# First expert's gating moved from VectorE to ScalarE and GpSimd, and the initial score-stack loads split into query and key halves

A Trainium2 kernel in raw Bass, reviewed for correctness before it was run.

## The reference

~~~python
import numpy as np
import jax
import jax.numpy as jnp
def _softmax(x, axis=-1):
    return jax.nn.softmax(x, axis=axis)
def _gelu(x):
    return jax.nn.gelu(x, approximate=True)
def _silu(x):
    return jax.nn.silu(x)
def _sigmoid(x):
    return jax.nn.sigmoid(x)
def _layernorm(x, axis=-1, eps=1e-05):
    m = jnp.mean(x, axis=axis, keepdims=True)
    v = jnp.var(x, axis=axis, keepdims=True)
    return (x - m) / jnp.sqrt(v + eps)
def _scatter_add(tgt, idx, src, axis=0):
    return tgt.at[idx].add(src)
def _segment_sum(src, seg, n):
    return jax.ops.segment_sum(src, seg, n)
kernel_name = 'mk_prb_d1_jaxref_r8_3ff0d7'
def setup_inputs(seed: int=0):
    np.random.seed(seed)
    _w = jnp.asarray
    def _L0_attn_setup():
        import jax, jax.numpy as jnp
        import numpy as np
        D_MODEL = 128
        N_HEADS = 16
        N_GROUPS = 4
        D_HEAD = D_MODEL // N_HEADS
        HPG = N_HEADS // N_GROUPS
        B, T = (2, 256)
        def _rope(x):
            t, d = (x.shape[2], x.shape[3])
            pos = jnp.arange(t, dtype=jnp.float32)[:, None]
            freq = jnp.exp(-(jnp.arange(0, d, 2, dtype=jnp.float32) / d) * jnp.log(jnp.float32(10000.0)))
            angle = pos * freq
            cos, sin = (jnp.cos(angle), jnp.sin(angle))
            xe, xo = (x[..., ::2], x[..., 1::2])
            re = xe * cos - xo * sin
            ro = xe * sin + xo * cos
            return jnp.stack([re, ro], axis=-1).reshape(x.shape)
        key = jax.random.key(seed)
        ks = jax.random.split(key, 10)
        s = 0.02
        return {'x': jax.random.normal(ks[0], (B, T, D_MODEL), dtype=jnp.float32), 'Wq': jax.random.normal(ks[1], (D_MODEL, D_MODEL), dtype=jnp.float32) * s, 'bq': jax.random.normal(ks[2], (D_MODEL,), dtype=jnp.float32) * s, 'Wk': jax.random.normal(ks[3], (D_MODEL, N_GROUPS * D_HEAD), dtype=jnp.float32) * s, 'bk': jax.random.normal(ks[4], (N_GROUPS * D_HEAD,), dtype=jnp.float32) * s, 'Wv': jax.random.normal(ks[5], (D_MODEL, N_GROUPS * D_HEAD), dtype=jnp.float32) * s, 'bv': jax.random.normal(ks[6], (N_GROUPS * D_HEAD,), dtype=jnp.float32) * s, 'Wo': jax.random.normal(ks[7], (D_MODEL, D_MODEL), dtype=jnp.float32) * s, 'bo': jax.random.normal(ks[8], (D_MODEL,), dtype=jnp.float32) * s}
    _L0_attn_in = _L0_attn_setup()
    def _L0_ffn_setup():
        import jax, jax.numpy as jnp
        import numpy as np
        B, S, H, DFF, E, K = (2, 256, 128, 256, 8, 2)
        def _moe(x, Wg, W1, b1, W2, b2, W3, b3):
            Bm, Sm, Hm = x.shape
            xt = x.reshape(-1, Hm)
            gout = xt @ Wg.T
            topv, topi = jax.lax.top_k(gout, K)
            w = jax.nn.softmax(topv, axis=-1)
            comb = jnp.einsum('tke,tk->te', jax.nn.one_hot(topi, E, dtype=x.dtype), w)
            g = jnp.einsum('th,efh->etf', xt, W1) + b1[:, None, :]
            v = jnp.einsum('th,efh->etf', xt, W2) + b2[:, None, :]
            h = jax.nn.silu(g) * v
            eo = jnp.einsum('etf,ehf->eth', h, W3) + b3[:, None, :]
            out = jnp.einsum('eth,te->th', eo, comb)
            return out.reshape(Bm, Sm, Hm)
        key = jax.random.key(seed)
        ks = jax.random.split(key, 8)
        sc_h = 1.0 / np.sqrt(H)
        sc_f = 1.0 / np.sqrt(DFF)
        x = jax.random.normal(ks[0], (B, S, H), dtype=jnp.float32)
        Wg = jax.random.uniform(ks[1], (E, H), jnp.float32, -sc_h, sc_h)
        W1 = jax.random.uniform(ks[2], (E, DFF, H), jnp.float32, -sc_h, sc_h)
        b1 = jax.random.uniform(ks[3], (E, DFF), jnp.float32, -sc_h, sc_h)
        W2 = jax.random.uniform(ks[4], (E, DFF, H), jnp.float32, -sc_h, sc_h)
        b2 = jax.random.uniform(ks[5], (E, DFF), jnp.float32, -sc_h, sc_h)
        W3 = jax.random.uniform(ks[6], (E, H, DFF), jnp.float32, -sc_f, sc_f)
        b3 = jax.random.uniform(ks[7], (E, H), jnp.float32, -sc_f, sc_f)
        return {'x': x, 'Wg': Wg, 'W1': W1, 'b1': b1, 'W2': W2, 'b2': b2, 'W3': W3, 'b3': b3}
    _L0_ffn_in = _L0_ffn_setup()
    _d = {'L0_attn_x': _L0_attn_in['x'], 'L0_attn_Wq': _L0_attn_in['Wq'], 'L0_attn_bq': _L0_attn_in['bq'], 'L0_attn_Wk': _L0_attn_in['Wk'], 'L0_attn_bk': _L0_attn_in['bk'], 'L0_attn_Wv': _L0_attn_in['Wv'], 'L0_attn_bv': _L0_attn_in['bv'], 'L0_attn_Wo': _L0_attn_in['Wo'], 'L0_attn_bo': _L0_attn_in['bo'], 'L0_ffn_Wg': _L0_ffn_in['Wg'], 'L0_ffn_W1': _L0_ffn_in['W1'], 'L0_ffn_b1': _L0_ffn_in['b1'], 'L0_ffn_W2': _L0_ffn_in['W2'], 'L0_ffn_b2': _L0_ffn_in['b2'], 'L0_ffn_W3': _L0_ffn_in['W3'], 'L0_ffn_b3': _L0_ffn_in['b3']}
    _x0 = _d['L0_attn_x']
    _d['L0_attn_x'] = jax.random.normal(jax.random.fold_in(jax.random.key(seed), 1), (2, 1024, 128), dtype=_x0.dtype)
    del _x0
    return _d
def reference(L0_attn_x, L0_attn_Wq, L0_attn_bq, L0_attn_Wk, L0_attn_bk, L0_attn_Wv, L0_attn_bv, L0_attn_Wo, L0_attn_bo, L0_ffn_Wg, L0_ffn_W1, L0_ffn_b1, L0_ffn_W2, L0_ffn_b2, L0_ffn_W3, L0_ffn_b3):
    def _L0_attn_ref(x, Wq, bq, Wk, bk, Wv, bv, Wo, bo):
        import jax, jax.numpy as jnp
        import numpy as np
        D_MODEL = 128
        N_HEADS = 16
        N_GROUPS = 4
        D_HEAD = D_MODEL // N_HEADS
        HPG = N_HEADS // N_GROUPS
        B, T = (2, 256)
        def _rope(x):
            t, d = (x.shape[2], x.shape[3])
            pos = jnp.arange(t, dtype=jnp.float32)[:, None]
            freq = jnp.exp(-(jnp.arange(0, d, 2, dtype=jnp.float32) / d) * jnp.log(jnp.float32(10000.0)))
            angle = pos * freq
            cos, sin = (jnp.cos(angle), jnp.sin(angle))
            xe, xo = (x[..., ::2], x[..., 1::2])
            re = xe * cos - xo * sin
            ro = xe * sin + xo * cos
            return jnp.stack([re, ro], axis=-1).reshape(x.shape)
        b, t, _ = x.shape
        q = (x @ Wq + bq).reshape(b, t, N_HEADS, D_HEAD).transpose(0, 2, 1, 3)
        k = (x @ Wk + bk).reshape(b, t, N_GROUPS, D_HEAD).transpose(0, 2, 1, 3)
        v = (x @ Wv + bv).reshape(b, t, N_GROUPS, D_HEAD).transpose(0, 2, 1, 3)
        k = jnp.repeat(k, HPG, axis=1)
        v = jnp.repeat(v, HPG, axis=1)
        q = _rope(q)
        k = _rope(k)
        scale = jnp.float32(np.sqrt(D_HEAD))
        scores = jnp.einsum('bhtd,bhsd->bhts', q, k) / scale
        causal = jnp.tril(jnp.ones((t, t), dtype=bool))
        scores = jnp.where(causal, scores, -jnp.inf)
        probs = jax.nn.softmax(scores, axis=-1)
        attn = jnp.einsum('bhts,bhsd->bhtd', probs, v)
        out = attn.transpose(0, 2, 1, 3).reshape(b, t, N_HEADS * D_HEAD)
        return out @ Wo + bo
    def _L0_ffn_ref(x, Wg, W1, b1, W2, b2, W3, b3):
        import jax, jax.numpy as jnp
        import numpy as np
        B, S, H, DFF, E, K = (2, 256, 128, 256, 8, 2)
        def _moe(x, Wg, W1, b1, W2, b2, W3, b3):
            Bm, Sm, Hm = x.shape
            xt = x.reshape(-1, Hm)
            gout = xt @ Wg.T
            topv, topi = jax.lax.top_k(gout, K)
            w = jax.nn.softmax(topv, axis=-1)
            comb = jnp.einsum('tke,tk->te', jax.nn.one_hot(topi, E, dtype=x.dtype), w)
            g = jnp.einsum('th,efh->etf', xt, W1) + b1[:, None, :]
            v = jnp.einsum('th,efh->etf', xt, W2) + b2[:, None, :]
            h = jax.nn.silu(g) * v
            eo = jnp.einsum('etf,ehf->eth', h, W3) + b3[:, None, :]
            out = jnp.einsum('eth,te->th', eo, comb)
            return out.reshape(Bm, Sm, Hm)
        return _moe(x, Wg, W1, b1, W2, b2, W3, b3)
    x = L0_attn_x
    xn = _layernorm(x, axis=-1)
    x = x + _L0_attn_ref(xn, L0_attn_Wq, L0_attn_bq, L0_attn_Wk, L0_attn_bk, L0_attn_Wv, L0_attn_bv, L0_attn_Wo, L0_attn_bo) + _L0_ffn_ref(xn, L0_ffn_Wg, L0_ffn_W1, L0_ffn_b1, L0_ffn_W2, L0_ffn_b2, L0_ffn_W3, L0_ffn_b3)
    return x
_drawn_inputs = setup_inputs
def setup_inputs(seed=0):
    import zlib
    import numpy as np
    out = dict(_drawn_inputs(seed))
    spreads = {}
    factors = {'L0_attn_Wq': 8.0,
     'L0_attn_bq': 8.0,
     'L0_attn_Wk': 8.0,
     'L0_attn_bk': 8.0,
     'L0_attn_Wv': 8.0,
     'L0_attn_bv': 8.0,
     'L0_attn_Wo': 8.0,
     'L0_attn_bo': 2.709,
     'L0_ffn_b1': 8.0,
     'L0_ffn_b2': 8.0,
     'L0_ffn_b3': 4.187}
    for name, (base, spread) in spreads.items():
        noise = np.random.default_rng([zlib.crc32(name.encode()), seed]).standard_normal(out[name].shape)
        drawn = base * np.exp(spread * noise) if base else spread * noise
        out[name] = jnp.asarray(drawn.astype(out[name].dtype))
    for name, factor in factors.items():
        out[name] = (out[name] * factor).astype(out[name].dtype)
    return out
~~~

## The kernel before

This version passed the check below.

Parts that the change does not touch are left out, as marked.

~~~python
from contextlib import ExitStack
import concourse.bass as bass
from concourse import mybir
ALU = mybir.AluOpType
ACT = mybir.ActivationFunctionType
F32 = mybir.dt.float32
F32R = mybir.dt.float32r
BF16 = mybir.dt.bfloat16
AX_X = mybir.AxisListType.X
P = 128
B, T, D = 2, 1024, 128
HEADS, GROUPS, DH = 16, 4, 8
HPG = HEADS // GROUPS
E, DFF = 8, 256
TB = T // P
NTB = B * TB
NG = B * GROUPS
EPS = 1e-5
MASKED = -1e30
PARTS = 3
M_ROW = PARTS * PARTS * DH
PACK = {}
# ... lines 23 to 27 left out
PACK_N = _at
CONST = {}
# ... lines 30 to 34 left out
CONST_N = _at
CONST_FIRST = CONST["cosq"][0]
UNITS = 36
STEPS = 10
STEP_PARTS = [
# ... lines 40 to 50 left out
P_UNITS = []
STEP_LAST_UNIT = []
STEP_OF_UNIT = []
for _s, _parts in enumerate(STEP_PARTS):
# ... lines 55 to 68 left out
    STEP_LAST_UNIT.append(len(P_UNITS) - 1)
assert len(P_UNITS) == UNITS
HAS_DIAGONAL = [any(t0 == j * P for j, t0, n in parts) for parts in STEP_PARTS]
MASKS = sum(HAS_DIAGONAL)
S_UNITS = []
for _h in range(HPG):
# ... lines 75 to 79 left out
    S_UNITS.append([(_h, 1, 0, 256, 0), (_h, 5, 512, 256, 256)])
assert len(S_UNITS) == UNITS
RING_PER_GROUP = UNITS + 3
CHUNKS = 8
CHUNK = B * T // CHUNKS
POSITIONS = 40
PV_AT = {5: 0, 9: 1, 11: 2, 15: 3, 19: 4, 22: 5, 26: 6, 30: 7, 33: 8, 35: 9}
EVAC_AT = {12: 0, 36: 1}
OT_AT = {14: 0, 38: 1}
M_AT = 33
MOE_ITEMS = []
for _c in range(CHUNKS):
    MOE_ITEMS += [(_c, "up0"), (_c, "up1")] + ([(_c - 1, "down")] if _c else [])
MOE_ITEMS.append((CHUNKS - 1, "down"))
MOE_INDEX = {_item: _i for _i, _item in enumerate(MOE_ITEMS)}
def _spread(first, last, n):
    at = {}
    span = last - first + 1
    for i in range(n):
        at.setdefault(first + i * span // n, []).append(i)
    return at
S_AT = _spread(3, 31, UNITS)
P_AT = _spread(0, 33, UNITS)
MOE_AT = {}
for _i, _item in enumerate(MOE_ITEMS):
    MOE_AT.setdefault(min((_i * 8 + 2) // 5, 36) if _i < 23 else 38, []).append(_item)
H_LATER = 1
FIRST_SPAN = UNITS + 8
FIRST_MOE_AT = {_p: [MOE_ITEMS[_i] for _i in _which] for _p, _which in _spread(0, FIRST_SPAN - 2, len(MOE_ITEMS)).items()}
FIRST_TURN_AT = UNITS + 1
FIRST_UP_LATER, FIRST_DOWN_LATER = 1, 1
Q1_PART_AT = (6, 10, 14)
COMB_AT = (18, 20, 22, 24)
def up_count(c, f):
    return 2 * c + f + 1
TAIL_AT = {1: [("turn", 0, 0)], 4: [("turn", 0, 1)], 7: [("project", 0, 0)], 10: [("project", 0, 1)],
           20: [("turn", 1, 0)], 24: [("project", 1, 0)]}
TAIL_END = [("turn", 1, 1), ("project", 1, 1)]
TAIL_INDEX = {}
_i = 0
for _p in range(POSITIONS):
    for _w in TAIL_AT.get(_p, []) + ([("outputs", 1, OT_AT[_p])] if _p in OT_AT else []):
        TAIL_INDEX[_w] = _i
        _i += 1
# ... lines 124 to 126 left out
def attention_and_experts(nc, x, pack, const, wa, wd, zrow, out):
    q_dram = nc.dram_tensor("q_parts", (NG, PARTS, DH, HPG * T), BF16).ap()
    k_dram = nc.dram_tensor("k_parts", (NG, PARTS, DH, T), BF16).ap()
    with ExitStack() as ctx:
        def sb(name, shape, dt=F32):
            return ctx.enter_context(nc.sbuf_tensor(name, shape, dt))
        def sem(name):
            return ctx.enter_context(nc.semaphore(name))
# ... lines 135 to 149 left out
        k_part = sb("k_part", [P, PARTS, 512], BF16)
        qs = sb("qs", [P, 2, HPG * T], BF16)
        ks = sb("ks", [P, 2, T], BF16)
        vt = sb("vt", [P, NG, TB, 32])
# ... lines 154 to 181 left out
        bank = [ctx.enter_context(nc.psum_tensor(f"bank{i}", [P, 512], F32)) for i in range(8)]
# ... lines 183 to 210 left out
        part_due = sem("part_due")
        part_done = sem("part_done")
        q_stored = [sem(f"q_stored{b}") for b in range(B)]
        q_first = sem("q_first")
        k_stored = [sem(f"k_stored{b}") for b in range(B)]
        gate_due = sem("gate_due")
# ... lines 217 to 223 left out
        own = sem("own")
        stack_loaded = sem("stack_loaded")
        v_loaded = sem("v_loaded")
        w_loaded = [sem(f"w_loaded{par}") for par in range(2)]
        w_split = sem("w_split")
        comb_copied = sem("comb_copied")
        m_loaded = sem("m_loaded")
        minus_loaded = sem("minus_loaded")
        p_full = sem("p_full")
        exp_done = sem("exp_done")
        mask_done = sem("mask_done")
        pv_step = sem("pv_step")
        o_copied = sem("o_copied")
        r_full = sem("r_full")
        r_free = sem("r_free")
        mx_done = sem("mx_done")
        mrow_done = sem("mrow_done")
        up_made = sem("up_made")
        act_made = sem("act_made")
        factor_made = sem("factor_made")
        h_begun = sem("h_begun")
        h_made = sem("h_made")
        down_made = sem("down_made")
        acc_added = sem("acc_added")
        stored = sem("stored")
        P_CREDIT, R_CREDIT, PT_CREDIT, O_CREDIT, ACC_CREDIT = 2, 3, 4, 1, 2
        waited = sem("waited")
        STACK_DMAS = PARTS + 1 + 1
        PART_BASE = {"q0": 0, "k": 2 * PARTS, "q1": 3 * PARTS}
        block = ctx.enter_context(nc.Block())
        def wait_apart(eng, semaphore, value):
            eng.wait_ge(semaphore, value)
            eng.sem_inc(waited, 1)
        @block.sync
        def _(sp):
            def load_stack(m, par):
                for a in range(PARTS):
                    r = a * PARTS * DH
                    sp.dma_start(qs[r:r + PARTS * DH, par, :],
                                 q_dram[bass.ds(m, 1), a].to_broadcast([PARTS, DH, HPG * T])).then_inc(stack_loaded, 16)
                sp.dma_start(ks[0:M_ROW, par, :],
                             k_dram[bass.ds(m, 1)].rearrange("o a d t -> o (a d) t")
                             .to_broadcast([PARTS, PARTS * DH, T])).then_inc(stack_loaded, 16)
                sp.dma_start(qs[M_ROW:M_ROW + PARTS, par, :], zrow[0:PARTS, :]).then_inc(stack_loaded, 16)
            def load_v(m, par):
                sp.dma_start(vcur[:, par].rearrange("p j c -> p (j c)"),
                             vt[:, bass.ds(m, 1)].rearrange("p o j c -> p (o j c)")).then_inc(v_loaded, 16)
            def load_expert(m, par):
                sp.dma_start(w_raw[:, par, :], wa[bass.ds(m, 1)].rearrange("o p c -> (o p) c")).then_inc(w_loaded[par], 16)
                sp.dma_start(w_down[:, par, :], wd[bass.ds(m, 1)].rearrange("o p c -> (o p) c")).then_inc(w_loaded[par], 16)
            def load_maxima(m, par):
                sp.wait_ge(mrow_done, m + 1)
                for c in range(PARTS):
                    sp.dma_start(qs[M_ROW + c:M_ROW + c + 1, par, :], mrow[:, c, :]).then_inc(m_loaded, 16)
            def group(n, half, experts):
                sp.wait_ge(exp_done, n * UNITS + P_CREDIT)
                load_stack(n + 1, 1 - half)
                sp.wait_ge(pv_step, n * STEPS + PT_CREDIT)
                load_v(n + 1, 1 - half)
                if experts:
                    sp.wait_ge(acc_added, n * CHUNKS + CHUNKS + ACC_CREDIT)
                    load_expert(n + 2, half)
                load_maxima(n + 1, 1 - half)
            for b in range(B):
                sp.dma_start(xs[:, b * TB:(b + 1) * TB, :], x[b].rearrange("(i p) c -> p i c", p=P))\
                    .then_inc(x_loaded[b], 16)
            sp.dma_start(pk[:, :], pack).then_inc(pack_loaded, 16)
            for e in range(2):
                load_expert(e, e)
            sp.wait_ge(cleared, 2)
            for par in range(2):
                sp.dma_start(ks[M_ROW:M_ROW + PARTS, par, :], zrow[PARTS:2 * PARTS, 0:T]).then_inc(minus_loaded, 16)
            def store_q(b, g):
                for a in range(PARTS):
                    dst = q_dram[GROUPS * b + g, a].rearrange("d (h t) -> h d t", h=HPG)
                    sp.dma_start(dst, q_part[32 * g:32 * (g + 1), a, :]).then_inc(q_first if b + g == 0 else q_stored[b], 16)
            def store_k(b):
                for a in range(PARTS):
                    for half in range(2):
                        c = 2 * b + half
                        dst = k_dram[GROUPS * b:GROUPS * (b + 1), a, :, half * 512:(half + 1) * 512]
                        sp.dma_start(dst, k_part[32 * c:32 * (c + 1), a, :]).then_inc(k_stored[b], 16)
            sp.wait_ge(part_done, PART_BASE["q0"] + 2 * PARTS)
            store_q(0, 0)
            sp.wait_ge(part_done, PART_BASE["k"] + PARTS)
            store_k(0)
            sp.wait_ge(q_first, 16 * PARTS)
            sp.wait_ge(k_stored[0], 16 * 2 * PARTS)
            load_stack(0, 0)
            for g in range(1, GROUPS):
                store_q(0, g)
            store_k(1)
            sp.wait_ge(v_made, 2)
            load_v(0, 0)
            sp.wait_ge(q_stored[0], 16 * (GROUPS - 1) * PARTS)
            sp.wait_ge(k_stored[1], 16 * 2 * PARTS)
            sp.wait_ge(part_done, PART_BASE["q1"] + 2 * PARTS)
            for g in range(GROUPS):
                store_q(1, g)
            sp.wait_ge(q_stored[1], 16 * GROUPS * PARTS)
            load_maxima(0, 0)
# ... lines 325 to 335 left out
        def _(pool):
            def split_expert(m, par, turn):
                wait_apart(pool, w_loaded[par], 32 * (turn + 1))
                pool.tensor_copy(w_h[:, par, :], w_raw[:, par, 0:2 * DFF]).then_inc(w_split, 1)
                pool.tensor_scalar(half_b1[:, par, :], w_raw[:, par, 2 * DFF:2 * DFF + 2], 0.5, None, ALU.mult)\
                    .then_inc(w_split, 1)
                pool.wait_ge(w_split, 3 * m + 1)
                pool.tensor_tensor(w_l[:, par, :], w_raw[:, par, 0:2 * DFF], w_h[:, par, :].bitcast(F32),
                                   ALU.subtract).then_inc(w_split, 1)
            def tokens_weights(m, par):
                pool.tensor_copy(comb_cur[:, par, :], comb[:, bass.ds(m, 1), :].rearrange("p o i -> p (o i)"))\
                    .then_inc(comb_copied, 1)
            def mask(n, half, s):
                wait_apart(pool, exp_done, n * UNITS + STEP_LAST_UNIT[s] + 1 + P_CREDIT)
                width = sum(w for _, _, w in STEP_PARTS[s])
                c = 0
                for _, _, w in STEP_PARTS[s]:
                    v = pt[:, (half * STEPS + s) % 4, 0:HPG * width].rearrange("p (h c) -> p h c", h=HPG)[:, :, c:c + P]
                    ins = pool.affine_select(out=v, in_=v, compare_op=ALU.is_ge, fill=0.0, base=0,
                                             pattern=[[0, HPG], [1, P]], channel_multiplier=-1)
                    c += w
                ins.then_inc(mask_done, 1)
            def expert_h(m, c, f):
                h = hh[:, c % 2, f, :]
                pool.wait_ge(factor_made, m * 2 * CHUNKS + up_count(c, f))
                pool.tensor_tensor(h_part[:, f, :], th[:, c % 2, f, :], h, ALU.mult).then_inc(h_begun, 1)
                pool.wait_ge(h_begun, m * 2 * CHUNKS + up_count(c, f))
                pool.tensor_tensor(h, h_part[:, f, :], h, ALU.add).then_inc(h_made, 1)
            def group(n, half, front, k=None):
                for pos in range(POSITIONS):
                    for s in range(STEPS):
                        if STEP_LAST_UNIT[s] in P_AT.get(pos, []) and HAS_DIAGONAL[s]:
                            mask(n, half, s)
                    if front:
                        for c, kind in MOE_AT.get(pos - H_LATER, []):
                            if kind != "down":
                                expert_h(n + 1, c, int(kind[2]))
                    if k is not None and pos == 12:
                        split_expert(n + 2, half, k + 1)
                        tokens_weights(n + 2, half)
                if front:
                    for pos in range(POSITIONS - H_LATER, POSITIONS):
                        assert all(kind == "down" for c, kind in MOE_AT.get(pos, []))
            pool.memset(qs[:, :, :].bitcast(F32), 0.0).then_inc(cleared, 1)
            pool.memset(ks[:, :, :].bitcast(F32), 0.0).then_inc(cleared, 1)
            pool.memset(vt[:, :, :, :], 0.0).then_inc(cleared, 1)
            pool.wait_ge(cleared, 3)
            pool.memset(vt[:, :, :, DH:DH + 1], 1.0).then_inc(cleared, 1)
            for b in range(B):
                pool.wait_ge(x_loaded[b], 16)
            pool.wait_ge(pack_loaded, 16)
            pool.tensor_tensor(acc[:, :, :], xs[:, :, :], pkc("bo").unsqueeze(1).to_broadcast([P, NTB, D]), ALU.add)\
                .then_inc(acc_begun, 1)
            for i in range(4):
                pool.wait_ge(xh_done, i + 1)
                pool.tensor_tensor(xl[:, 512 * i:512 * (i + 1)], xT[:, 512 * i:512 * (i + 1)],
                                   xh[:, 512 * i:512 * (i + 1)].bitcast(F32), ALU.subtract).then_inc(xl_done, 1)
            for e in range(2):
                split_expert(e, e, 0)
            pool.wait_ge(comb_done, 1)
            for e in range(2):
                tokens_weights(e, e)
            for c in range(CHUNKS):
                for f in range(2):
                    expert_h(0, c, f)
            with pool.Fori(0, NG // 2 - 1) as k:
                for half in range(2):
                    group(2 * k + half, half, True, k)
            group(NG - 2, 0, True)
            group(NG - 1, 1, False)
        @block.scalar
        def _(act):
            def exp_unit(n, half, u, banks):
                s = STEP_OF_UNIT[u]
                first = STEP_LAST_UNIT[s - 1] + 1 if s else 0
                if u == first:
                    act.wait_ge(pv_step, n * STEPS + s + 1)
                act.wait_ge(p_full, n * UNITS + u + 1)
                at = (u - first) * 512
                nc.scalar.activation(pt[:, (half * STEPS + s) % 4, at:at + 512], banks[u % len(banks)][:, :], ACT.Exp)\
                    .then_inc(exp_done, 1)
            def expert_act(m, par, c, f, banks=2):
                act.wait_ge(up_made, m * 2 * CHUNKS + 2 * c + f + 1)
                src = m_bank[MOE_INDEX[c, f"up{f}"] % banks][:, 0:CHUNK]
                nc.scalar.activation(th[:, c % 2, f, :], src, ACT.Tanh, bias=half_b1[:, par, f:f + 1], scale=0.5)
                nc.scalar.activation(zz[:, c % 2, f, :], src, ACT.Identity, bias=half_b1[:, par, f:f + 1], scale=0.5)\
                    .then_inc(act_made, 1)
            def copy_outputs(n, x):
                act.wait_ge(pv_step, n * STEPS + (3, STEPS)[x] + PT_CREDIT)
                nc.scalar.copy(o_t[:, x, :], o_bank[:, :]).then_inc(o_copied, 1)
            def group(n, half, front):
                for pos in range(POSITIONS):
                    for u in P_AT.get(pos, []):
                        exp_unit(n, half, u, p_bank if front else last_p_bank)
                    if front:
                        for c, kind in MOE_AT.get(pos, []):
                            if kind != "down":
                                expert_act(n + 1, 1 - half, c, int(kind[2]))
                    if pos in EVAC_AT:
                        copy_outputs(n, EVAC_AT[pos])
            act.dma_start(cn[:, 0:CONST_FIRST], const[:, 0:CONST_FIRST]).then_inc(const_loaded, 16)
            act.dma_start(cn[:, CONST_FIRST:CONST_N], const[:, CONST_FIRST:CONST_N]).then_inc(tables_loaded, 16)
            act.sem_inc(exp_done, P_CREDIT)
            act.sem_inc(o_copied, O_CREDIT)
            for b in range(B):
                act.wait_ge(var_due, b + 1)
                nc.scalar.activation(deviation[:, TB * b:TB * (b + 1)], rstd[:, TB * b:TB * (b + 1)], ACT.Sqrt)\
                    .then_inc(deviation_done, 1)
            for i in range(4):
                act.wait_ge(xT_made, i + 1)
                nc.scalar.copy(xT[:, 512 * i:512 * (i + 1)], bank[i][:, :]).then_inc(xT_done, 1)
            for i in range(4):
                nc.scalar.copy(xh[:, 512 * i:512 * (i + 1)], bank[i][:, :]).then_inc(xh_done, 1)
            def round_q(b, a):
                for c in range(2):
                    act.wait_ge(part_due, PART_BASE[f"q{b}"] + 2 * a + c + 1)
                    half = slice(512 * c, 512 * (c + 1))
                    nc.scalar.copy(q_part[:, a, half], rope_a[:, half]).then_inc(part_done, 1)
            for a in range(PARTS):
                round_q(0, a)
            for a in range(PARTS):
                act.wait_ge(part_due, PART_BASE["k"] + a + 1)
                nc.scalar.copy(k_part[:, a, :], krope_a[:, :]).then_inc(part_done, 1)
            act.wait_ge(gate_due, 1)
            nc.scalar.activation(gcol[:, 3, :], gcol[:, 2, :], ACT.Exp).then_inc(gate_exp, 1)
            for u in range(FIRST_SPAN):
                for c, kind in FIRST_MOE_AT.get(u, []):
                    if kind != "down":
                        expert_act(0, 0, c, int(kind[2]), 3)
                if u - 1 in Q1_PART_AT:
                    a = Q1_PART_AT.index(u - 1)
                    if a == 0:
                        act.wait_ge(q_first, 16 * PARTS)
                        act.wait_ge(q_stored[0], 16 * (GROUPS - 1) * PARTS)
                    round_q(1, a)
                if u in COMB_AT:
                    i = COMB_AT.index(u)
                    act.wait_ge(comb_turned, i + 1)
                    nc.scalar.copy(comb_t[:, 512 * i:512 * (i + 1)], bank[i % 2][0:E, :]).then_inc(comb_t_done, 1)
            with act.Fori(0, NG // 2 - 1) as k:
                for half in range(2):
                    group(2 * k + half, half, True)
# ... lines 478 to 480 left out
        def _(dve):
# ... lines 482 to 487 left out
            def score_unit(m, u, r):
                wait_apart(dve, r_full, m_ring(m) + r + 1)
                b = r_bank[r % len(r_bank)]
                for h, i, s0, w, c in S_UNITS[u]:
                    src = b[:, c:c + w]
                    if i < 4:
                        dst = mx[:, h, i:i + 1]
                    else:
                        dst = (mx_b if s0 else mx_a)[:, h, i - 4:i - 3]
                    if s0 + w == (i + 1) * P:
                        ins = dve.tensor_tensor_reduce(junk[:, r % len(r_bank), c:c + w], src, cnc("mask")[:, 512 - w:512],
                                                       1.0, MASKED, ALU.add, ALU.max, dst)
                    else:
                        ins = dve.tensor_reduce(dst, src, AX_X, ALU.max)
                ins.then_inc(r_free, 1)
            def m_ring(m):
                return m * RING_PER_GROUP
            def group_maxima(m):
                dve.wait_ge(r_free, m_ring(m) + ring["last_score"] + 1 + R_CREDIT)
                dve.tensor_tensor(mx[:, :, 4:8], mx_a[:, :, :], mx_b[:, :, :], ALU.max).then_inc(mx_done, 1)
            def maxima_rows(m, r, taken=1):
                dve.wait_ge(r_full, m_ring(m) + r + 1)
                src = r_bank[r % len(r_bank)][0:HPG * TB, 0:P]
                base = 3 * m
                dve.tensor_copy(mrow[:, 0, :], src).then_inc(mstep, 1)
                dve.wait_ge(mstep, base + 1)
                dve.tensor_tensor(mres[:, 0, :], src, mrow[:, 0, :], ALU.subtract).then_inc(r_free, taken)
                dve.wait_ge(r_free, m_ring(m) + r + taken + R_CREDIT)
                dve.tensor_copy(mrow[:, 1, :], mres[:, 0, :]).then_inc(mstep, 1)
# ... lines 517 to 520 left out
            mstep = sem("mstep")
            rlstep = sem("rlstep")
            def outputs(m, r, n, k, half, x):
                dve.wait_ge(r_full, m_ring(m) + r + 1)
                src = r_bank[r % len(r_bank)][:, :].rearrange("p (i h c) -> p i h c", i=4, h=HPG)
                flat = r_bank[r % len(r_bank)][:, :].rearrange("p (q c) -> p q c", c=32)
                dve.reciprocal(rl[:, x, :], flat[:, :, DH]).then_inc(rlstep, 1)
                dve.wait_ge(rlstep, 2 * n + x + 1)
                dst = on[:, 4 * x:4 * x + 4, bass.ds(k, 1), 32 * half:32 * half + 32]
                dst = dst.rearrange("p i o (h d) -> p (i o) h d", h=HPG)
                inv = rl[:, x, :].rearrange("p (i h) -> p i h", i=4).unsqueeze(3).to_broadcast([P, 4, HPG, DH])
                dve.tensor_tensor(dst, src[:, :, :, 0:DH], inv, ALU.mult).then_inc(r_free, 1)
            def expert_factor(m, par, c, f, banks):
                dve.wait_ge(act_made, m * 2 * CHUNKS + up_count(c, f))
                dve.scalar_tensor_tensor(out=hh[:, c % 2, f, :],
                                         in0=m_bank[MOE_INDEX[c, f"up{f}"] % banks][:, CHUNK:2 * CHUNK],
                                         scalar=w_raw[:, par, 2 * DFF + 2 + f:2 * DFF + 3 + f], in1=zz[:, c % 2, f, :],
                                         op0=ALU.add, op1=ALU.mult).then_inc(factor_made, 1)
            def expert_add(m, par, c, banks):
                if c == 0:
                    dve.wait_ge(comb_copied, m + 1)
                dve.wait_ge(down_made, m * CHUNKS + c + 1)
                for i in range(2):
                    t = 2 * c + i
                    ins = dve.scalar_tensor_tensor(out=acc[:, t, :], in0=m_bank[MOE_INDEX[c, "down"] % banks][:, D * i:D * (i + 1)],
                                                   scalar=comb_cur[:, par, t:t + 1], in1=acc[:, t, :],
                                                   op0=ALU.mult, op1=ALU.add)
                ins.then_inc(acc_added, 1)
            def moe(m, par, items, banks=2):
                for c, kind in items:
                    if kind == "down":
                        expert_add(m, par, c, banks)
                    else:
                        expert_factor(m, par, c, int(kind[2]), banks)
            def due(pos):
                return ([w for w in MOE_AT.get(pos - 2, []) if w[1] != "down"]
                        + [w for w in MOE_AT.get(pos - 1, []) if w[1] == "down"])
            def group(n, k, half, front):
                m = n + 1
                r = 0
                for pos in range(POSITIONS):
                    if front:
                        moe(m, 1 - half, due(pos))
                    if front:
                        for u in S_AT.get(pos, []):
                            score_unit(m, u, r)
                            ring["last_score"] = r
# ... lines 568 to 581 left out
            for b in range(B):
# ... lines 583 to 593 left out
                for i in range(lo, hi):
                    ins = dve.tensor_scalar(xn[:, i, :], xs[:, i, :], meanvar[:, i, 0:1], rstd[:, i:i + 1],
                                            ALU.subtract, ALU.mult)
                ins.then_inc(xn_done, 1)
            dve.wait_ge(pack_loaded, 16)
            dve.wait_ge(const_loaded, 16)
            def rope(dst_a, dst_b, made, at, bank_q, bank_r, bias, bias_r, cos, sin):
                dve.wait_ge(made, at)
                dve.scalar_tensor_tensor(out=dst_a, in0=bank_q[:, :], scalar=pkc(bias), in1=cos, op0=ALU.add,
# ... lines 603 to 609 left out
            def part_q(b, a):
                for c in range(2):
# ... lines 612 to 615 left out
                    else:
                        dve.wait_ge(part_done, PART_BASE[f"q{b}"] + 2 * (a - 1) + c + 1)
                        other = q_part[:, a - 1, half]
                    dve.tensor_tensor(rope_a[:, half], rope_a[:, half], other, ALU.subtract if a else ALU.add)\
# ... lines 620 to 629 left out
            for a in range(PARTS - 1):
                dve.wait_ge(part_done, PART_BASE["k"] + a + 1)
                dve.tensor_tensor(krope_a[:, :], krope_a[:, :], k_part[:, a, :], ALU.subtract).then_inc(part_due, 1)
            for b in range(B):
                dve.wait_ge(vg_made, b + 1)
                if b == 0:
                    dve.wait_ge(cleared, 4)
                src = bank[2 + b][:, 0:TB * 40].rearrange("p (j c) -> p j c", c=40)
                for g in range(GROUPS):
                    ins = dve.tensor_tensor(vt[:, GROUPS * b + g, :, 0:DH], src[:, :, DH * g:DH * (g + 1)],
                                            pkc("bv")[:, DH * g:DH * (g + 1)].unsqueeze(1).to_broadcast([P, TB, DH]),
                                            ALU.add)
                dve.tensor_copy(gate[:, TB * b:TB * (b + 1), :], src[:, :, 32:40]).then_inc(v_made, 1)
            dve.wait_ge(v_made, 2)
            def col(i):
                return gcol[:, i, :].unsqueeze(2).to_broadcast([P, NTB, E])
            prio = cnc("prio").unsqueeze(1).to_broadcast([P, NTB, E])
            left = gate
            for i in range(2):
                best, eq, one = gcol[:, i, :], gtmp[:, 0], gtmp[:, 1 + i]
                link(dve.tensor_reduce(best, left[:, :, :], AX_X, ALU.max))
                link(dve.tensor_tensor(eq, left[:, :, :], col(i), ALU.is_equal))
                link(dve.tensor_tensor(eq, eq, prio, ALU.mult))
                link(dve.tensor_reduce(gcol[:, 4, :], eq, AX_X, ALU.max))
                link(dve.tensor_tensor(one, eq, col(4), ALU.is_equal))
                if i == 0:
                    link(dve.scalar_tensor_tensor(out=gtmp[:, 3], in0=one, scalar=-3e38, in1=gate[:, :, :],
                                                  op0=ALU.mult, op1=ALU.add))
                    left = gtmp[:, 3]
            dve.tensor_tensor(gcol[:, 2, :], gcol[:, 1, :], gcol[:, 0, :], ALU.subtract).then_inc(gate_due, 1)
            dve.wait_ge(gate_exp, 1)
            link(dve.tensor_scalar(gcol[:, 5, :], gcol[:, 3, :], 1.0, None, ALU.add))
            link(dve.reciprocal(gcol[:, 0, :], gcol[:, 5, :]))
            link(dve.tensor_tensor(gcol[:, 1, :], gcol[:, 3, :], gcol[:, 0, :], ALU.mult))
            dve.tensor_tensor(gtmp[:, 0], gtmp[:, 1], col(0), ALU.mult)
            link(dve.tensor_tensor(gtmp[:, 4], gtmp[:, 2], col(1), ALU.mult))
            dve.tensor_tensor(comb[:, :, :].rearrange("p e i -> p i e"), gtmp[:, 0], gtmp[:, 4], ALU.add)\
                .then_inc(comb_done, 1)
            dve.wait_ge(acc_begun, 1)
            dve.wait_ge(part_done, PART_BASE["q0"] + 2 * PARTS)
            for c in range(2):
                rope_q(1, c, bank[4 * c], bank[4 * c + 1])
            dve.wait_ge(acc_begun, 1)
            def first_due(u):
                return ([w for w in FIRST_MOE_AT.get(u - FIRST_UP_LATER, []) if w[1] != "down"]
                        + [w for w in FIRST_MOE_AT.get(u - FIRST_DOWN_LATER, []) if w[1] == "down"])
            r = 0
            for u in range(UNITS):
                if u in Q1_PART_AT:
                    part_q(1, Q1_PART_AT.index(u))
                moe(0, 0, first_due(u), 3)
                score_unit(0, u, r)
                ring["last_score"] = r
                r += 1
            for u in range(UNITS, FIRST_SPAN + FIRST_UP_LATER):
                if u == UNITS:
                    group_maxima(0)
                if u == FIRST_TURN_AT:
                    maxima_rows(0, r, RING_PER_GROUP - UNITS)
                moe(0, 0, first_due(u), 3)
            with dve.Fori(0, NG // 2 - 1) as k:
                for half in range(2):
                    group(2 * k + half, k, half, True)
            group(NG - 2, NG // 2 - 1, 0, True)
            def tail(r, what):
                kind, b, i = what
                dve.wait_ge(r_full, m_ring(NG) + r + 1)
                src = r_bank[r % len(r_bank)]
                if kind == "turn":
                    ins = dve.tensor_copy(on_t[:, b, 4 * i:4 * i + 4, :].rearrange("p i c -> p (i c)"), src[:, :])
                else:
                    dst = acc[:, TB * b + 4 * i:TB * b + 4 * i + 4, :].rearrange("p i c -> p (i c)")
                    ins = dve.tensor_tensor(dst, dst, src[:, :], ALU.add)
                ins.then_inc(r_free, 1)
            m = NG
            r = 0
            for pos in range(POSITIONS):
                for what in TAIL_AT.get(pos, []):
                    tail(r, what)
                    r += 1
# ... lines 710 to 716 left out
        def _(pe):
            def ring_fill(m, r):
                pe.wait_ge(r_free, m * RING_PER_GROUP + r + 1)
                return r_bank[r % len(r_bank)]
            def score_unit(m, par, u, r):
                if u == 0:
                    pe.wait_ge(stack_loaded, 16 * STACK_DMAS * (m + 1))
                dst = ring_fill(m, r)
                for h, i, s0, w, c in S_UNITS[u]:
# ... lines 726 to 729 left out
            def turn_maxima(m, r, made=1):
                dst = ring_fill(m, r)
                pe.wait_ge(mx_done, m + 1)
                pe.transpose(dst[0:HPG * TB, 0:P], mx[:, :, :].rearrange("p h i -> p (h i)"), ident)\
                    .then_inc(r_full, made)
            def prob_unit(n, par, u, banks=p_bank):
                if u == 0:
                    pe.wait_ge(m_loaded, 16 * PARTS * (n + 1))
                ago = P_CREDIT if u < P_CREDIT else len(banks)
                pe.wait_ge(exp_done, n * UNITS + u - ago + 1 + P_CREDIT)
                for h, j, t0, w, c in P_UNITS[u]:
                    mm = pe.matmul(banks[u % len(banks)][:, c:c + w], ks[:, par, j * P:(j + 1) * P],
                                   qs[:, par, h * T + t0:h * T + t0 + w], start=True, stop=True)
                mm.then_inc(p_full, 1)
            def pv(n, par, s):
# ... lines 745 to 747 left out
                if s in (0, 3):
                    pe.wait_ge(o_copied, 2 * n + x + 1)
                pe.wait_ge(exp_done, n * UNITS + STEP_LAST_UNIT[s] + 1 + P_CREDIT)
                if HAS_DIAGONAL[s]:
                    pe.wait_ge(mask_done, n * MASKS + sum(HAS_DIAGONAL[:s + 1]))
# ... lines 753 to 763 left out
            def turn_outputs(m, r, n, x):
# ... lines 765 to 768 left out
                mm.then_inc(r_full, 1)
            def free_bank(m, c, kind, banks):
                i = MOE_INDEX[c, kind]
                if i >= banks:
# ... lines 773 to 775 left out
                    else:
                        pe.wait_ge(factor_made, m * 2 * CHUNKS + up_count(before, int(what[2])))
                elif banks == 2:
                    pe.wait_ge(acc_added, m * CHUNKS + i - 1 + ACC_CREDIT)
                return m_bank[i % banks]
            def moe(m, par, items, banks=2):
                for c, kind in items:
                    if kind != "down":
# ... lines 784 to 788 left out
                        for i in range(2):
                            w = slice(DFF * i + P * f, DFF * i + P * (f + 1))
                            for a, (wt, xt) in enumerate(((w_h, xh), (w_h, xl), (w_l, xh))):
                                mm = pe.matmul(dst[:, CHUNK * i:CHUNK * (i + 1)], wt[:, par, w], xt[:, tok],
                                               start=(a == 0), stop=(a == 2))
                        mm.then_inc(up_made, 1)
                    else:
                        pe.wait_ge(h_made, m * 2 * CHUNKS + up_count(c, 1))
                        dst = free_bank(m, c, kind, banks)
                        for i in range(2):
# ... lines 799 to 913 left out
def _tables():
# ... lines 915 to 920 left out
    sin = np.repeat(np.sin(angle), 2, axis=1).T * np.tile(np.array([-1, 1], np.float32), DH // 2)[:, None]
    scale = np.float32(1) / np.sqrt(np.float32(DH))
    c[:, slice(*CONST["cosq"])] = np.tile(cos, (HEADS, 1)) * scale
    c[:, slice(*CONST["sinq"])] = np.tile(sin, (HEADS, 1)) * scale
    for name, t in (("cosk", cos), ("sink", sin)):
        halves = [np.tile(t[:, 512 * (i % 2):512 * (i % 2) + 512], (GROUPS, 1)) for i in range(4)]
# ... lines 927 to 933 left out
def kernel(**inputs):
# ... lines 935 to 942 left out
    wide = {"Wq": a["Wq"], "Wqr": a["Wq"][:, swap], "Wk": a["Wk"], "Wkr": a["Wk"][:, swap[:32]],
            "Wvg": np.concatenate([a["Wv"], a["Wg"].T], axis=1), "bq": a["bq"][:, None], "bqr": a["bq"][swap][:, None],
            "bk": np.tile(a["bk"], 4)[:, None], "bkr": np.tile(a["bk"][swap[:32]], 4)[:, None],
            "bv": np.tile(a["bv"][None], (P, 1)), "Wo": a["Wo"], "bo": np.tile(a["bo"][None], (P, 1))}
# ... lines 947 to 958 left out
    args = [nc.dram_tensor(n, v.shape, _mybir.dt.from_np(v.dtype), kind="ExternalInput").ap()
            for n, v in arrays.items()]
    args.append(nc.dram_tensor("out_x", (B, T, D), F32, kind="ExternalOutput").ap())
# ... lines 962 to 964 left out
~~~

## The change

During the first expert, VectorE is busy with score maxima, so its share of the gated product moves to engines with slack. ScalarE now forms tanh, the half-scaled gate, 1 + tanh and the biased value branch. GpSimd multiplies the three together. On the DMA side, the first group's query stack is loaded as soon as its own stores have landed, and each key part is stored as soon as it is rounded, so the first score matmul can start earlier.

~~~diff
--- before.py
+++ after.py
@@ -106,9 +106,9 @@
 H_LATER = 1
 FIRST_SPAN = UNITS + 8
 FIRST_MOE_AT = {_p: [MOE_ITEMS[_i] for _i in _which] for _p, _which in _spread(0, FIRST_SPAN - 2, len(MOE_ITEMS)).items()}
 FIRST_TURN_AT = UNITS + 1
-FIRST_UP_LATER, FIRST_DOWN_LATER = 1, 1
+FIRST_LATER = 1
 Q1_PART_AT = (6, 10, 14)
 COMB_AT = (18, 20, 22, 24)
 def up_count(c, f):
     return 2 * c + f + 1
@@ -238,8 +238,9 @@
         r_free = sem("r_free")
         mx_done = sem("mx_done")
         mrow_done = sem("mrow_done")
         up_made = sem("up_made")
+        tanh_made = sem("tanh_made")
         act_made = sem("act_made")
         factor_made = sem("factor_made")
         h_begun = sem("h_begun")
         h_made = sem("h_made")
@@ -255,17 +256,18 @@
             eng.wait_ge(semaphore, value)
             eng.sem_inc(waited, 1)
         @block.sync
         def _(sp):
-            def load_stack(m, par):
+            def load_stack_q(m, par):
                 for a in range(PARTS):
                     r = a * PARTS * DH
                     sp.dma_start(qs[r:r + PARTS * DH, par, :],
                                  q_dram[bass.ds(m, 1), a].to_broadcast([PARTS, DH, HPG * T])).then_inc(stack_loaded, 16)
+                sp.dma_start(qs[M_ROW:M_ROW + PARTS, par, :], zrow[0:PARTS, :]).then_inc(stack_loaded, 16)
+            def load_stack_k(m, par):
                 sp.dma_start(ks[0:M_ROW, par, :],
                              k_dram[bass.ds(m, 1)].rearrange("o a d t -> o (a d) t")
                              .to_broadcast([PARTS, PARTS * DH, T])).then_inc(stack_loaded, 16)
-                sp.dma_start(qs[M_ROW:M_ROW + PARTS, par, :], zrow[0:PARTS, :]).then_inc(stack_loaded, 16)
             def load_v(m, par):
                 sp.dma_start(vcur[:, par].rearrange("p j c -> p (j c)"),
                              vt[:, bass.ds(m, 1)].rearrange("p o j c -> p (o j c)")).then_inc(v_loaded, 16)
             def load_expert(m, par):
@@ -276,9 +278,10 @@
                 for c in range(PARTS):
                     sp.dma_start(qs[M_ROW + c:M_ROW + c + 1, par, :], mrow[:, c, :]).then_inc(m_loaded, 16)
             def group(n, half, experts):
                 sp.wait_ge(exp_done, n * UNITS + P_CREDIT)
-                load_stack(n + 1, 1 - half)
+                load_stack_q(n + 1, 1 - half)
+                load_stack_k(n + 1, 1 - half)
                 sp.wait_ge(pv_step, n * STEPS + PT_CREDIT)
                 load_v(n + 1, 1 - half)
                 if experts:
                     sp.wait_ge(acc_added, n * CHUNKS + CHUNKS + ACC_CREDIT)
@@ -298,19 +301,20 @@
                     dst = q_dram[GROUPS * b + g, a].rearrange("d (h t) -> h d t", h=HPG)
                     sp.dma_start(dst, q_part[32 * g:32 * (g + 1), a, :]).then_inc(q_first if b + g == 0 else q_stored[b], 16)
             def store_k(b):
                 for a in range(PARTS):
+                    sp.wait_ge(part_done, PART_BASE["k"] + a + 1)
                     for half in range(2):
                         c = 2 * b + half
                         dst = k_dram[GROUPS * b:GROUPS * (b + 1), a, :, half * 512:(half + 1) * 512]
                         sp.dma_start(dst, k_part[32 * c:32 * (c + 1), a, :]).then_inc(k_stored[b], 16)
             sp.wait_ge(part_done, PART_BASE["q0"] + 2 * PARTS)
             store_q(0, 0)
-            sp.wait_ge(part_done, PART_BASE["k"] + PARTS)
+            sp.wait_ge(q_first, 16 * PARTS)
+            load_stack_q(0, 0)
             store_k(0)
-            sp.wait_ge(q_first, 16 * PARTS)
             sp.wait_ge(k_stored[0], 16 * 2 * PARTS)
-            load_stack(0, 0)
+            load_stack_k(0, 0)
             for g in range(1, GROUPS):
                 store_q(0, g)
             store_k(1)
             sp.wait_ge(v_made, 2)
@@ -360,8 +364,15 @@
                 pool.wait_ge(factor_made, m * 2 * CHUNKS + up_count(c, f))
                 pool.tensor_tensor(h_part[:, f, :], th[:, c % 2, f, :], h, ALU.mult).then_inc(h_begun, 1)
                 pool.wait_ge(h_begun, m * 2 * CHUNKS + up_count(c, f))
                 pool.tensor_tensor(h, h_part[:, f, :], h, ALU.add).then_inc(h_made, 1)
+            def first_expert_h(c, f):
+                h = hh[:, c % 2, f, :]
+                pool.wait_ge(factor_made, up_count(c, f))
+                pool.tensor_tensor(h_part[:, f, :], th[:, c % 2, f, :], zz[:, c % 2, f, :], ALU.mult)\
+                    .then_inc(h_begun, 1)
+                pool.wait_ge(h_begun, up_count(c, f))
+                pool.tensor_tensor(h, h_part[:, f, :], h, ALU.mult).then_inc(h_made, 1)
             def group(n, half, front, k=None):
                 for pos in range(POSITIONS):
                     for s in range(STEPS):
                         if STEP_LAST_UNIT[s] in P_AT.get(pos, []) and HAS_DIAGONAL[s]:
@@ -396,9 +407,9 @@
             for e in range(2):
                 tokens_weights(e, e)
             for c in range(CHUNKS):
                 for f in range(2):
-                    expert_h(0, c, f)
+                    first_expert_h(c, f)
             with pool.Fori(0, NG // 2 - 1) as k:
                 for half in range(2):
                     group(2 * k + half, half, True, k)
             group(NG - 2, 0, True)
@@ -413,14 +424,28 @@
                 act.wait_ge(p_full, n * UNITS + u + 1)
                 at = (u - first) * 512
                 nc.scalar.activation(pt[:, (half * STEPS + s) % 4, at:at + 512], banks[u % len(banks)][:, :], ACT.Exp)\
                     .then_inc(exp_done, 1)
-            def expert_act(m, par, c, f, banks=2):
+            def expert_act(m, par, c, f):
                 act.wait_ge(up_made, m * 2 * CHUNKS + 2 * c + f + 1)
-                src = m_bank[MOE_INDEX[c, f"up{f}"] % banks][:, 0:CHUNK]
+                src = m_bank[MOE_INDEX[c, f"up{f}"] % 2][:, 0:CHUNK]
                 nc.scalar.activation(th[:, c % 2, f, :], src, ACT.Tanh, bias=half_b1[:, par, f:f + 1], scale=0.5)
                 nc.scalar.activation(zz[:, c % 2, f, :], src, ACT.Identity, bias=half_b1[:, par, f:f + 1], scale=0.5)\
                     .then_inc(act_made, 1)
+            def first_expert_act(c, f):
+                i = up_count(c, f)
+                act.wait_ge(up_made, i)
+                src = m_bank[MOE_INDEX[c, f"up{f}"] % 3]
+                nc.scalar.activation(th[:, c % 2, f, :], src[:, 0:CHUNK], ACT.Tanh, bias=half_b1[:, 0, f:f + 1],
+                                     scale=0.5).then_inc(tanh_made, 1)
+                nc.scalar.activation(zz[:, c % 2, f, :], src[:, 0:CHUNK], ACT.Identity, bias=half_b1[:, 0, f:f + 1],
+                                     scale=0.5).then_inc(act_made, 1)
+                act.wait_ge(tanh_made, i)
+                nc.scalar.activation(th[:, c % 2, f, :], th[:, c % 2, f, :], ACT.Identity,
+                                     bias=vt[:, 0, 0, DH:DH + 1], scale=1.0)
+                nc.scalar.activation(hh[:, c % 2, f, :], src[:, CHUNK:2 * CHUNK], ACT.Identity,
+                                     bias=w_raw[:, 0, 2 * DFF + 2 + f:2 * DFF + 3 + f], scale=1.0)\
+                    .then_inc(factor_made, 1)
             def copy_outputs(n, x):
                 act.wait_ge(pv_step, n * STEPS + (3, STEPS)[x] + PT_CREDIT)
                 nc.scalar.copy(o_t[:, x, :], o_bank[:, :]).then_inc(o_copied, 1)
             def group(n, half, front):
@@ -460,9 +485,9 @@
             nc.scalar.activation(gcol[:, 3, :], gcol[:, 2, :], ACT.Exp).then_inc(gate_exp, 1)
             for u in range(FIRST_SPAN):
                 for c, kind in FIRST_MOE_AT.get(u, []):
                     if kind != "down":
-                        expert_act(0, 0, c, int(kind[2]), 3)
+                        first_expert_act(c, int(kind[2]))
                 if u - 1 in Q1_PART_AT:
                     a = Q1_PART_AT.index(u - 1)
                     if a == 0:
                         act.wait_ge(q_first, 16 * PARTS)
@@ -529,12 +554,12 @@
                 dst = on[:, 4 * x:4 * x + 4, bass.ds(k, 1), 32 * half:32 * half + 32]
                 dst = dst.rearrange("p i o (h d) -> p (i o) h d", h=HPG)
                 inv = rl[:, x, :].rearrange("p (i h) -> p i h", i=4).unsqueeze(3).to_broadcast([P, 4, HPG, DH])
                 dve.tensor_tensor(dst, src[:, :, :, 0:DH], inv, ALU.mult).then_inc(r_free, 1)
-            def expert_factor(m, par, c, f, banks):
+            def expert_factor(m, par, c, f):
                 dve.wait_ge(act_made, m * 2 * CHUNKS + up_count(c, f))
                 dve.scalar_tensor_tensor(out=hh[:, c % 2, f, :],
-                                         in0=m_bank[MOE_INDEX[c, f"up{f}"] % banks][:, CHUNK:2 * CHUNK],
+                                         in0=m_bank[MOE_INDEX[c, f"up{f}"] % 2][:, CHUNK:2 * CHUNK],
                                          scalar=w_raw[:, par, 2 * DFF + 2 + f:2 * DFF + 3 + f], in1=zz[:, c % 2, f, :],
                                          op0=ALU.add, op1=ALU.mult).then_inc(factor_made, 1)
             def expert_add(m, par, c, banks):
                 if c == 0:
@@ -550,9 +575,9 @@
                 for c, kind in items:
                     if kind == "down":
                         expert_add(m, par, c, banks)
                     else:
-                        expert_factor(m, par, c, int(kind[2]), banks)
+                        expert_factor(m, par, c, int(kind[2]))
             def due(pos):
                 return ([w for w in MOE_AT.get(pos - 2, []) if w[1] != "down"]
                         + [w for w in MOE_AT.get(pos - 1, []) if w[1] == "down"])
             def group(n, k, half, front):
@@ -670,19 +695,18 @@
             for c in range(2):
                 rope_q(1, c, bank[4 * c], bank[4 * c + 1])
             dve.wait_ge(acc_begun, 1)
             def first_due(u):
-                return ([w for w in FIRST_MOE_AT.get(u - FIRST_UP_LATER, []) if w[1] != "down"]
-                        + [w for w in FIRST_MOE_AT.get(u - FIRST_DOWN_LATER, []) if w[1] == "down"])
+                return [w for w in FIRST_MOE_AT.get(u - FIRST_LATER, []) if w[1] == "down"]
             r = 0
             for u in range(UNITS):
                 if u in Q1_PART_AT:
                     part_q(1, Q1_PART_AT.index(u))
                 moe(0, 0, first_due(u), 3)
                 score_unit(0, u, r)
                 ring["last_score"] = r
                 r += 1
-            for u in range(UNITS, FIRST_SPAN + FIRST_UP_LATER):
+            for u in range(UNITS, FIRST_SPAN + FIRST_LATER):
                 if u == UNITS:
                     group_maxima(0)
                 if u == FIRST_TURN_AT:
                     maxima_rows(0, r, RING_PER_GROUP - UNITS)
~~~

## The check

The check is the build for the chip, then a run in the instruction-level simulator with its race detector on. The run must end, and the outputs must be finite and agree with the reference within bounds. The ways it can end:

A. it passes
B. a data race: two accesses to the same memory (SBUF, PSUM or DRAM) that nothing orders, a PSUM bank conflict among them
C. a semaphore race: a wait that different increments can meet, or an increment or clear that is not ordered with a wait and can change what the wait sees
D. deadlock or hang: instructions wait on each other for ever, whether the build finds the cycle, the simulator stops, or the run times out
E. NaN or inf turns up in an output or on the way
F. wrong values: finite, but they differ from the reference by more than the check allows
G. a read of memory that was never written or still holds another tile's data, or an access out of bounds
H. the build refuses the kernel: no space, an operand or instruction that the hardware rules do not allow, or a check of the builder such as low-precision accumulation
I. the chip stops the program with an error

## The review, before the run

**Algebra.** The old path was `hh=(v+b2)*zz`, then `th*hh+hh`. The new path is `(th+1)*zz`, then times `v+b2`. The product is the same. The b2 column `2 * DFF + 2 + f` and the `half_b1` column are unchanged.

**`factor_made`, which deserves the least trust.** ScalarE now increments it 16 times for expert 0, and VectorE increments it from expert 1 on.
- VectorE's increment 17 waits for `act_made` >= 17. ScalarE reaches that only after its own sixteenth `factor_made`, so the two sources are ordered.
- ScalarE still increments `act_made` 16 times in the first phase, so the base `m * 2 * CHUNKS` holds.
- GpSimd waits 1..16, then 17 and up, and each value has one possible source.

**`th`.** The tanh write increments `tanh_made`, and `act.wait_ge(tanh_made, i)` closes the same-engine read-after-write, with `i` running 1..16. The in-place add has no increment of its own. The later `hh` activation on the same in-order engine carries `factor_made`. The old code used the same pattern (`th`, then `zz` with `act_made`).

**Reuse of `th`, `zz`, `hh` at c+2.**
- Item (c+2, up0) has index 3c+5, and (c, down) has index 3c+4.
- TensorE waits `h_made` for both halves of c before that down, so `up_made` for c+2 follows GpSimd's reads of `th` and `zz`.
- It also follows TensorE's reads of `hh`, because matmuls complete in order.
- Expert 1's chunk 0 follows (7, down) the same way.

**PSUM.** Both halves of an up bank are now read by ScalarE. `factor_made` sits on the last of those reads, and `free_bank` waits for it three items later. VectorE reads only down banks in this phase. TensorE no longer learns VectorE's progress from `factor_made`. The ring's `r_free` wait at unit u already proves VectorE finished unit u-3, and the old `factor_made` waits reached back at least as far up to unit 35. After that `mx_done` takes over.

**New ScalarE operands.**
- `vt[:, 0, 0, DH:DH+1]` is fp32 and set to 1.0 under the fourth `cleared`. VectorE waits `cleared` 4 before the instruction that raises `gate_due`, and ScalarE waits `gate_due` before this phase. Nothing shown writes that column later.
- `w_raw[:, 0]` is ordered by DMA, GpSimd's split, TensorE, then `up_made`. Its reload waits `acc_added` >= 10, which needs all eight expert-0 adds.

**GpSimd.** `first_expert_h` keeps one `h_begun` and one `h_made` per call, 16 in all. `h_part` is reused in the same order as before.

**VectorE schedule.** `first_due` now returns only downs. The last item sits at position 23*43//24 = 41, so its add falls at 42, inside the loop that ends at 44. All eight adds are issued.

**Deadlock.** ScalarE's only new wait is on its own tanh. TensorE's bank waits lose one hop, since ScalarE answers them directly. Item 3 at position 5 needs `factor_made` 1, produced at ScalarE position 0. `round_q(1, a)` at 7, 11, 15 still needs VectorE at 6, 10, 14. No cycle appears.

**SP.**
- `stack_loaded` gets 3+1 increments from the query half and 1 from the key half, so `STACK_DMAS` = 5 holds.
- `q_first` is waited before `q_dram` is read, and `k_stored[0]` (96) before `k_dram`.
- `store_k` waits `part_done` 7, 8, 9, which matches the rounding order. In the second call these values have already been reached.
- `qs` was cleared before its first load. The `zrow` rows still land before the maxima, because `mrow_done` depends on the scores, which depend on all five DMAs.

**Numerics.** 1 + tanh loses small bits near -1, as the old add did. If `hh` is a reduced matmul dtype, one intermediate is rounded, as before.

**Not visible.** The declarations of `th`, `zz` and `hh` are left out. Aliasing with a VectorE buffer would be new exposure, but nothing shown suggests it.

Chances: A 90, B 3, C 2, D 1.5, E 0.5, F 1, G 0.5, H 1, I 0.5.

Forecast: A.

## The result

The version passed the check.

## Why

The change moves three producers. Each keeps one chain of waits, and the counts still close.

**`factor_made` has one source per phase.** ScalarE raises it 16 times in `first_expert_act`, and VectorE raises it from expert 1 on. VectorE's first increment follows `dve.wait_ge(act_made, m * 2 * CHUNKS + up_count(c, f))`, which is 17 at m = 1. ScalarE gives the seventeenth `act_made` after its own sixteenth `factor_made` in program order. `first_due` returns only downs, so VectorE adds nothing early. Had it still returned ups, there would have been 32 increments against waits 1 to 16, and GpSimd could have started on a half-made product (not run).

**The in-place `th`.** The tanh carries `tanh_made`, and `act.wait_ge(tanh_made, i)` stands before the add of one, with i from 1 to 16. Without that wait, ScalarE would read its own write with only the `zz` activation, and no wait, between the two (not run). The add has no increment. The `hh` activation behind it on the same engine carries `factor_made`, as `zz` carried `act_made` for `th` before.

**The product.** `first_expert_h` forms (th + 1) · zz and then multiplies by `h`, which is v + b2. In exact arithmetic that equals the old th·h + h with h = (v + b2)·zz. If `expert_h(0, c, f)` had stayed, it would have given (th + 2)(v + b2) without zz: finite and wrong (not run).

**Reuse two chunks later.** (c, down) has index 3c + 4 and (c + 2, up0) has index 3c + 5, for c up to 5. TensorE waits `h_made` for both halves before the down, then fills the later up. Its `up_made` therefore follows GpSimd's reads of `th` and `zz` and TensorE's own reads of `hh`.

**Banks.** `first_expert_act` indexes modulo 3. The two-bank `expert_act` and `expert_factor` now fix modulo 2 and serve only later experts. For the first expert, both halves of an up bank are read by ScalarE, and `factor_made` sits on the last read.

**The bias operands.** `vt[:, 0, 0, DH:DH + 1]` becomes 1.0 under the fourth `cleared`. VectorE passes `dve.wait_ge(cleared, 4)` before it raises `gate_due`, and ScalarE passes `act.wait_ge(gate_due, 1)` before its first expert item. The reload of `w_raw[:, 0]` waits `acc_added` at 8 + 2 = 10, after all eight expert-0 adds.

**The DMA split.** The query half gives `stack_loaded` 3 + 1 increments of 16 and the key half gives 1, so `STACK_DMAS` = 5 holds. `q_first` is awaited in full before `q_dram` is read, and `k_stored[0]` before `k_dram`. `store_k` waits for 7, 8 and 9. With `+ a` in place of `+ a + 1`, it could have stored a part before it was rounded (not run).

**What is not settled.** One pass does not show that each wait is needed, how far the values lie from the bound, or whether the kernel became faster. The declarations of `th`, `zz` and `hh`, part of `free_bank`, and TensorE's first phase are left out above.

## On a chip

The PSUM page says that two engines on one bank and quadrant at once raise an error and spoil data, so the new ScalarE reads of the upper bank half rely on the same waits on a chip. `factor_made` on the `hh` activation also stands for the earlier, unmarked write of `th`. The page calls ScalarE's queue strict FIFO, but nothing shown measures that an earlier activation's write is visible when a later one signals.

## The review in hindsight

The forecast was right. The deciding step was the split ownership of `factor_made`: "ScalarE reaches that only after its own sixteenth `factor_made`, so the two sources are ordered." That closes the place where a second producer could have met the first one's waits, and the review rightly called it the least trusted.

The index arithmetic for reuse, 3c + 4 against 3c + 5, and the position of the last down, 41 with its add at 42, hold when recounted.

One step is thinner than the rest. "After that `mx_done` takes over" states an ordering for the positions past unit 35 without a count, and TensorE's loop for that phase is left out above, so it could not be closed there. The pass does not contradict it.

## What to carry to other kernels

When work moves to another engine for one phase only, list every increment of the semaphore it signals. Where waits count the old owner's increments alone, show that the first increment of the next owner is ordered after the old owner's last one, for instance by a wait for that one or, where it is on a compute instruction, for an increment on a later compute instruction of the old owner. Then recheck that the consumer's formula matches what the new producer leaves in each buffer, and that an in-place step on one engine waits for the write before it. When a group of DMAs is split, recount its total against the waits.
